# A change to a kernel

A Trainium2 kernel in Tile. Each change is traced through the code before it is run; then its result is given, and at the end why.

## The inputs

The reference program's inputs, by name, type and shape:

~~~text
L0_attn_x: float32 [16, 256, 256]
L0_attn_wq_codes: float32 [256, 2048]
L0_attn_wq_scales: float32 [8, 2048]
L0_attn_bq: float32 [2048]
L0_attn_wk_codes: float32 [256, 2048]
L0_attn_wk_scales: float32 [8, 2048]
L0_attn_bk: float32 [2048]
L0_attn_wv_codes: float32 [256, 2048]
L0_attn_wv_scales: float32 [8, 2048]
L0_attn_bv: float32 [2048]
L0_attn_wo_codes: float32 [2048, 256]
L0_attn_wo_scales: float32 [64, 256]
L0_attn_bo: float32 [256]
L0_ffn_gate_weight: float32 [64, 256]
L0_ffn_Wg: float32 [64, 176, 256]
L0_ffn_Wu: float32 [64, 176, 256]
L0_ffn_Wd: float32 [64, 256, 176]
L0_ffn_Sg: float32 [352, 256]
L0_ffn_Su: float32 [352, 256]
L0_ffn_Sd: float32 [256, 352]
~~~

## The kernel

This version passes the check below. Parts that the changes do not touch are left out, as marked.

~~~python
import math
from contextlib import ExitStack
import concourse.bass as bass
import concourse.tile as tile
from concourse import mybir
from concourse._compat import with_exitstack
from concourse.masks import make_identity, make_upper_triangular
F32 = mybir.dt.float32
F32R = mybir.dt.float32r
I32 = mybir.dt.int32
U32 = mybir.dt.uint32
AF = mybir.ActivationFunctionType
ALU = mybir.AluOpType
AX = mybir.AxisListType
PSUM = bass.MemoryType.PSUM
P = 128
B, S, D = 16, 256, 256
NH, HD = 16, 128
FEAT = NH * HD
T = B * S
NC = T // P
DC = D // P
QB = 32
HPG = 4
NPC = NH // HPG
E, M, CAP, K = 64, 176, 96, 6
NG, TG, GS = 8, 3, 8
MH = M // 2
MA, MC = 112, 64
MS = 352
EPS = 1e-5
SC = 1.0 / math.sqrt(HD)
FLOOR = -87.3
EG = 4
CG = 4
MS_CH = [(0, 128), (128, 128), (256, 96)]
RW = D + 16
ME, MW = D + 1, D + 1 + K
EWB = 7
NY = 3
EY = 44
SG0 = NC // CG // 2
LOW = 0xFFF
BARRIER = (2, 2, 0, 1, 2, 3, 2, 1)
MANT = 0x7FFFFF
@with_exitstack
def block_kernel(ctx, tc, x, wq, sq, wk, sk, wv, sv, wo, so, bqk, bv, bo, gateT, wg, wu, wd, sgT, suT, sdT, out):
# ... lines 48 to 50 left out
    dram = ctx.enter_context(tc.tile_pool(name="dram", bufs=1, space=bass.MemoryType.DRAM))
    h_d = dram.tile([T, D], F32, name="h_d")
    hT_d = dram.tile([P, NC // CG, DC, CG * P], F32, name="hT_d")
    ovT_d = dram.tile([E, T], F32, name="ovT_d")
    buf_d = dram.tile([E * CAP, RW], F32, name="buf_d")
    y_ds = [dram.tile([T, D], F32, name=f"y{i}_d") for i in range(NY)]
    def sum_rows(i, c0, c1):
        return y_ds[i].rearrange("(p c) d -> p c d", p=P)[:, c0:c1, :]
    keep = ctx.enter_context(tc.tile_pool(name="keep", bufs=1))
    lastt = keep.tile([P, E], F32, name="lastt")
    ident = keep.tile([P, P], F32, name="ident")
    eps_t = keep.tile([P, 1], F32, name="eps_t")
# ... lines 63 to 65 left out
    def behind_stored(ins, g):
        for s in stored[g].values():
            tc.add_manual_dep(
                ins.ins, s.ins.name,
                mybir.DependencyInfo(mybir.DependencyClass.Sync, mybir.DependencyReason.DATA), reason="residual in place",
            )
    def layer_stats(pool, src, n, tag, out):
        st = pool.tile([P, n, 6], F32, tag=f"{tag}st", name=f"{tag}st")
        mv = pool.tile([P, n, 2], F32, tag=f"{tag}mv", name=f"{tag}mv")
        for c in range(n):
            nc.vector.bn_stats(st[:, c, :], src[:, c, :])
            nc.vector.bn_aggr(mv[:, c, :], st[:, c, :])
            if c == 1 and n > 2:
                yield
        sd = pool.tile([P, n], F32, tag=f"{tag}sd", name=f"{tag}sd")
        rs = pool.tile([P, n], F32, tag=f"{tag}rs", name=f"{tag}rs")
# ... lines 82 to 85 left out
    def attention(split):
# ... lines 87 to 89 left out
        rc = ph0.enter_context(tc.tile_pool(name="rc" + nm_, bufs=1, side="right"))
        psm = ph0.enter_context(tc.tile_pool(name="psm" + nm_, bufs=2, side="right", space=PSUM, reuse_waits="tile"))
        rt = None
        xs = rc.tile([P, NC, D], F32, name="xs")
        wp = ph1.enter_context(tc.tile_pool(name="wp" + nm_, bufs=1))
        cp = ph1.enter_context(tc.tile_pool(name="cp" + nm_, bufs=1))
        at = ph1.enter_context(tc.tile_pool(name="at" + nm_, bufs=2))
        ps = ph1.enter_context(tc.tile_pool(name="ps" + nm_, bufs=2, space=PSUM))
        tri0 = rc.tile([P, P], F32, name="tri0")
        make_upper_triangular(nc, tri0, diag=False)
        tri = rc.tile([P, P], F32R, name="tri")
        nc.vector.tensor_copy(tri, tri0)
        ones = rc.tile([P, P], F32R, name="ones")
        nc.vector.tensor_scalar(ones, tri0, 0.0, 1.0, ALU.mult, ALU.add)
        iota = rc.tile([P, E], F32, name="iota")
        nc.gpsimd.iota(iota, [[1, E]], base=0, channel_multiplier=0, allow_small_or_imprecise_dtypes=True)
        base = rc.tile([P, E], F32, name="base")
# ... lines 107 to 109 left out
        tokid = rc.tile([P, NC], F32, name="tokid")
        nc.gpsimd.iota(tokid, [[P, NC]], base=0, channel_multiplier=1, allow_small_or_imprecise_dtypes=True)
        toki = rc.tile([P, NC], I32, name="toki")
        nc.gpsimd.iota(toki, [[1, NC]], base=0, channel_multiplier=NC)
        far = rc.tile([P, 1], F32, name="far")
        nc.gpsimd.iota(far, [[0, 1]], base=8192, channel_multiplier=8192, allow_small_or_imprecise_dtypes=True)
        nc.vector.memset(lastt, 0.0)
        run = rc.tile([P, E], F32, name="run")
        nc.vector.memset(run, 0.0)
        stage = ExitStack()
        wk2 = stage.enter_context(tc.tile_pool(name="wk2" + nm_, bufs=2, side="right"))
        NR = HPG * P // QB
        under = wk2.tile([NR, HPG * P], F32, tag="sb", name="under", bufs=2)
        nc.gpsimd.iota(under, [[1, HPG * P]], base=0, channel_multiplier=-QB, allow_small_or_imprecise_dtypes=True)
        sel = wk2.tile([NR, HPG, P], wt, name="sel", bufs=1)
        from0 = wk2.tile([NR, HPG * P], F32, tag="scale", name="from0", bufs=4)
# ... lines 126 to 129 left out
        zero = cp.tile([P, 256], F32, name="zero")
        empty = cp.tile([CAP, RW], F32, name="empty")
# ... lines 132 to 134 left out
        FW = HPG * HD
# ... lines 136 to 142 left out
        def piece_of(nm, j):
            codes, scales = views[nm]
            if nm == "wo":
                return codes[:, j * HPG : (j + 1) * HPG, :], scales[j * NR : (j + 1) * NR, :]
            return codes[:, :, j * FW : (j + 1) * FW], scales[:, j * FW : (j + 1) * FW]
        def fetch(nm, j):
            codes, scales = piece_of(nm, j)
            a, f = codes.shape[1] // 2, codes.shape[2]
            s = wk2.tile([NR, FW], F32, tag="scale", name=f"s{nm}{j}", bufs=4)[0 : scales.shape[0], 0:f]
            nc.sync.dma_start(s, scales)
            cs = []
            for i in range(2):
                c = wk2.tile([P, a, f], F32, tag="codes", name=f"c{nm}{j}_{i}", bufs=7)
                nc.sync.dma_start(c, codes[:, i * a : (i + 1) * a, :])
                cs.append(c.rearrange("p a f -> p (a f)"))
            fetched[nm, j] = cs, s
        def make_piece(nm, j, on_path):
            n, f = (HPG, D) if nm == "wo" else (DC, FW)
            ws[nm, j] = wp.tile([P, n, f], wt, tag=f"{nm}{j}", name=f"{nm}{j}")
# ... lines 162 to 164 left out
            if split:
                sr = wk2.tile([NR, FW], F32R, tag="sr", name=f"sr{nm}{j}", bufs=1)[0:r, 0:f]
                nc.scalar.copy(sr, s)
                s = sr
            for i in range(2):
                half = slice(i * FW, (i + 1) * FW)
                pb = psm.tile([P, FW], F32, tag="misc", name=f"sp{nm}{j}_{i}")
# ... lines 172 to 177 left out
                else:
                    sb = wk2.tile([P, FW], F32, tag="sb", name=f"sb{nm}{j}_{i}", bufs=2)
                    nc.scalar.copy(sb, pb)
                    nc.gpsimd.tensor_mul(w[:, half], cs[i], sb)
        with tc.manual_schedule(engines={mybir.EngineType.SP}):
# ... lines 183 to 186 left out
            bqk_t = cp.tile([P, NH, 2], F32, name="bqk_t")
            nc.scalar.dma_start(bqk_t, bqk)
            bv_t = cp.tile([P, NH], F32, name="bv_t")
# ... lines 190 to 198 left out
            bo_t = rc.tile([P, D], F32, name="bo_t")
            nc.sync.dma_start(bo_t, bo.partition_broadcast(P))
            gate_t = rc.tile([P, DC, E], F32, name="gate_t")
            last_in = nc.sync.dma_start(gate_t, gateT.rearrange("(c p) e -> p c e", p=P))
        if split:
            bits = cp.tile([P, FW], I32, name="bits")
            nc.vector.memset(bits, 0)
            sc_bits = cp.tile([P, 4, P], I32, name="sc_bits")
# ... lines 207 to 211 left out
        def parts_of(pool, shape, tag, name, bufs):
            if not split:
                return [pool.tile(shape, F32, tag=tag, name=name, bufs=bufs)]
            return [pool.tile(shape, F32R, tag=f"{tag}{i}", name=f"{name}_{i}", bufs=bufs) for i in range(2)]
        def clear_slots():
            with tc.issue_after(marks[-1].ins):
                nc.vector.memset(empty[:, 0:D], 0.0)
            slots = buf_d.rearrange("(g c j) d -> j c g d", c=CAP, j=EG)
            for j in range(EG):
                nc.sync.dma_start(slots[j], empty.unsqueeze(1).to_broadcast([CAP, E // EG, RW]))
        def clear_sums(i):
            with tc.issue_after(marks[-1].ins):
                nc.vector.memset(zero, 0.0)
            c0 = 0 if i else SG0 * CG
            nc.sync.dma_start(sum_rows(i, c0, NC), zero.unsqueeze(1).to_broadcast([P, NC - c0, D]))
        in_mv = cp.tile([P, NC, 2], F32, name="in_mv")
        in_rs = cp.tile([P, NC], F32, name="in_rs")
        in_done = [0]
        def in_stats(c0, n, finish=True):
            for c in range(c0, c0 + n):
                st = at.tile([P, 6], F32, tag="inst", name=f"inst{c}")
                nc.vector.bn_stats(st, xs[:, c, :])
                nc.vector.bn_aggr(in_mv[:, c, :], st)
            if finish:
                done = slice(in_done[0], c0 + n)
                in_done[0] = c0 + n
                nc.scalar.activation(in_rs[:, done], in_mv[:, done, 1], AF.Sqrt, bias=eps_t)
                nc.vector.reciprocal(in_rs[:, done], in_rs[:, done])
        xnT = {}
        def norm_in(b):
            xn = at.tile([P, 2, D], F32, tag="xn", name=f"xn{b}")
# ... lines 243 to 247 left out
            pt = psm.tile([P, DC, S], F32, tag="misc", name=f"xnp{b}")
# ... lines 249 to 256 left out
        def project_v(b, j, c):
            if c == 0:
                vs[b, j] = at.tile([P, 2, FW], F32, tag="v", name=f"v{b}_{j}", bufs=2)
            pv = psm.tile([P, FW], F32, tag="misc", name=f"pv{b}_{j}_{c}")
            terms = [(x, dc) for dc in range(DC) for x in xnT[b]]
            for i, (x, dc) in enumerate(terms):
                nc.tensor.matmul(
                    pv, lhsT=x[:, dc, c * P : (c + 1) * P], rhs=ws["wv", j][:, dc, :],
                    start=i == 0, stop=i == len(terms) - 1,
                )
            nc.scalar.copy(vs[b, j][:, c, :], pv)
        qks, pexp, pT, oT = {}, {}, {}, {}
        marks = []
        def project_qk(b, h):
            j, o = h // HPG, (h % HPG) * HD
            pq = ps.tile([P, 2, S], F32, tag="qk", name=f"pq{b}_{h}")
            for m, w in enumerate((ws["wq", j], ws["wk", j])):
                terms = [(x, dc) for dc in range(DC) for x in xnT[b]]
                for i, (x, dc) in enumerate(terms):
                    nc.tensor.matmul(
                        pq[:, m, :], lhsT=w[:, dc, o : o + HD], rhs=x[:, dc, :],
                        start=i == 0, stop=i == len(terms) - 1,
                    )
            qk = at.tile([P, 2, S], F32, tag="qk", name=f"qk{b}_{h}", bufs=3)
            marks[0:] = [nc.vector.tensor_tensor(qk, pq, bqk_t[:, h, :].unsqueeze(2).to_broadcast([P, 2, S]), ALU.add)]
            qks[b, h] = qk
        def scores(b, h):
            qk = qks.pop((b, h))
            sc = ps.tile([P, 2, S], F32, tag="sc", name=f"sc{b}_{h}")
            for c in range(2):
                nc.tensor.matmul(sc[:, c, :], lhsT=qk[:, 0, c * P : (c + 1) * P], rhs=qk[:, 1, :], start=True, stop=True)
            nm = at.tile([P, 2], F32, tag="nm", name=f"nm{b}_{h}")
            nc.vector.tensor_reduce(nm, sc, AX.X, ALU.max, negate=True)
            nms = at.tile([P, 2], F32, tag="nms", name=f"nms{b}_{h}")
            nc.vector.tensor_scalar_mul(nms, nm, SC)
            pe = at.tile([P, 2, S], F32, tag="pe", name=f"pe{b}_{h}", bufs=3)
            ssum = at.tile([P, 2], F32, tag="ssum", name=f"ssum{b}_{h}")
# ... lines 294 to 297 left out
            rs = at.tile([P, 2], F32, tag="rsum", name=f"rsum{b}_{h}")
# ... lines 299 to 302 left out
        def turn(b, h):
            pe = pexp.pop((b, h))
            pt = ps.tile([P, 2, S], F32, tag="pt", name=f"pt{b}_{h}", bufs=1)
            for kc in range(2):
                for c in range(2):
                    nc.tensor.transpose(pt[:, kc, c * P : (c + 1) * P], pe[:, c, kc * P : (kc + 1) * P], ident)
            pT[b, h] = at.tile([P, 2, S], F32, tag="pT", name=f"pT{b}_{h}")
            nc.scalar.copy(pT[b, h], pt)
        def weigh(b, h):
# ... lines 312 to 315 left out
            po = ps.tile([P, S], F32, tag="o", name=f"po{b}_{h}", bufs=1)
# ... lines 317 to 324 left out
        def project_out(b):
            g = b // 2
            if b % 2 == 0:
                att[g] = rt.tile([P, CG, D], F32, tag="att", name=f"att{g}", bufs=1)
            o = oT.pop(b)
            for c in range(2):
                pp = psm.tile([P, D], F32, tag="misc", name=f"pp{b}_{c}")
                terms = [(x, h) for h in range(NH) for x in o]
                for i, (x, h) in enumerate(terms):
                    nc.tensor.matmul(
                        pp, lhsT=x[:, h, c * P : (c + 1) * P], rhs=ws["wo", h // HPG][:, h % HPG, :],
                        start=i == 0, stop=i == len(terms) - 1,
                    )
                nc.vector.tensor_tensor(att[g][:, (b % 2) * 2 + c, :], pp, bo_t, ALU.add)
        def last_tokens():
            pl = psm.tile([E, P], F32, tag="misc", name="lastp")
            nc.tensor.transpose(pl, lastt, ident)
            lf = rt.tile([E, 1], F32, name="lf")
            nc.vector.tensor_reduce(lf, pl, AX.X, ALU.max)
            li = rt.tile([E, 1], I32, name="li")
            nc.vector.tensor_copy(li, lf)
            hl = rt.tile([E, D], F32, name="hl")
# ... lines 347 to 353 left out
        def put_last():
            ins = nc.gpsimd.dma_start(buf_d.rearrange("(g c j) d -> g c j d", c=CAP, j=EG)[:, CAP - 1, :, 0:D], hls[0])
            tc.declare_no_dep(ins.ins, group="scatter" + nm_, reason="the scatters fill no last slot")
            tc.add_to_no_dep_group("scatter" + nm_, ins.ins)
        def route(c0, n):
# ... lines 359 to 362 left out
            def halves():
                for c in range(0, n, 2):
                    yield range(c, c + 2)
            def tile_of(*shape, dt=F32, tag, bufs=1):
                t = rt.tile([P, CG * shape[0], *shape[1:]], dt, tag=tag, name=f"{tag}{c0}", bufs=bufs)
                return t[:, 0 : n * shape[0]]
            a = att[g][:, c1 : c1 + n, :]
            out = []
# ... lines 371 to 391 left out
            for cs in halves():
                for c in cs:
                    nc.vector.tensor_scalar(
                        h[:, c, 0:D], x1[:, c, :], mv[:, c, 0:1], rs[:, c : c + 1], ALU.subtract, ALU.mult
                    )
                if fine and cs[0] == 0:
                    yield
            nc.gpsimd.dma_start(h_d.rearrange("(c p) d -> p c d", p=P)[:, c0 : c0 + n, :], h[:, :, 0:D])
# ... lines 400 to 402 left out
            hT = rt.tile([P, DC, CG * P], F32, tag="hT", name=f"hT{c0}")[:, :, 0 : n * P]
            for dc in range(DC):
                pt = psm.tile([P, n * P], F32, tag="misc", name=f"hp{c0}_{dc}")
# ... lines 406 to 410 left out
            pl = psm.tile([P, n, E], F32, tag="misc", name=f"pl{c0}")
# ... lines 412 to 481 left out
            nc.vector.tensor_tensor(mk, mkf, oh4[:, :, 1, :], ALU.subtract)
            if not final:
                yield
            runs = rt.tile([P, CG + 1, E], F32R, tag="runs", name=f"runs{c0}")
            nc.vector.tensor_copy(runs[:, 0, :], run)
            for c in range(n):
# ... lines 488 to 490 left out
                )
                if fine and c == 1:
                    yield
            nc.vector.tensor_copy(run, runs[:, n, :].bitcast(F32))
            pp = psm.tile([P, n, E], F32, tag="misc", name=f"pos{c0}")
# ... lines 496 to 524 left out
            ov = tile_of(1, 8, tag="ov")
            nc.vector.tensor_scalar(ov, sv, 0.0, far, ALU.is_equal, ALU.mult)
            si = tile_of(1, 8, dt=I32, tag="si", bufs=2)
            nc.vector.scalar_tensor_tensor(si, ov, -1.0, sv, ALU.add, ALU.add)
            for c in range(n):
                for k in range(K):
                    ins = nc.gpsimd.indirect_dma_start(
                        out=buf_d[:, :],
                        out_offset=bass.IndirectOffsetOnAxis(ap=si[:, c, k : k + 1], axis=0),
                        in_=h[:, c, :], in_offset=None,
                        bounds_check=E * CAP - 1, oob_is_err=False,
                    )
                    tc.declare_no_dep(ins.ins, group="scatter" + nm_, reason="no two write one row within the bound")
                    tc.add_to_no_dep_group("scatter" + nm_, ins.ins)
            if final:
                put_last()
            yield
            wov = tile_of(1, E, tag="z")
            nc.vector.tensor_tensor(wov, mkf, low, ALU.subtract)
            nc.vector.tensor_tensor(ez, ez, zr.unsqueeze(2).to_broadcast([P, n, E]), ALU.mult)
            nc.vector.tensor_tensor(wov, wov, ez, ALU.mult)
            pt = psm.tile([E, n * P], F32, tag="misc", name=f"wovp{c0}")
            for c in range(n):
                nc.tensor.transpose(pt[:, c * P : (c + 1) * P], wov[:, c, :], ident)
            yield
            ovT = rt.tile([P, DC, CG * P], F32, tag="hT", name=f"ovT{c0}")[0:E, 0, 0 : n * P]
            nc.scalar.copy(ovT, pt)
            nc.scalar.dma_start(ovT_d[:, c0 * P : (c0 + n) * P], ovT)
        def check_codes(n):
            todo = [(nm, j, i) for nm in views for j in range(NPC) for i in range(2)]
            if chks:
                with tc.issue_after(marks[-1].ins):
                    nc.vector.tensor_tensor(bits, bits, chks.pop(), ALU.bitwise_or)
            if n < len(todo):
                nm, j, i = todo[n]
                codes = piece_of(nm, j)[0]
                a = codes.shape[1] // 2
                t = rt.tile([P, a, codes.shape[2]], F32, tag="chk", name=f"chk{nm}{j}_{i}")
                nc.sync.dma_start(t, codes[:, i * a : (i + 1) * a, :])
                chks.append(t.rearrange("p a f -> p (a f)").bitcast(I32))
        chks = []
        def find_bits():
            nc.vector.tensor_scalar(bits, bits, LOW, None, ALU.bitwise_and)
            nc.vector.tensor_scalar(sc_bits, sc_bits, MANT, None, ALU.bitwise_and)
            f2 = cp.tile([P, 2], F32, name="f2")
            nc.vector.tensor_reduce(f2[:, 0:1], bits, AX.X, ALU.max)
            nc.vector.tensor_reduce(f2[:, 1:2], sc_bits.rearrange("p a b -> p (a b)"), AX.X, ALU.max)
            f1 = cp.tile([P, 1], F32, name="f1")
            nc.vector.tensor_reduce(f1, f2, AX.X, ALU.max)
            pf = psm.tile([1, P], F32, tag="misc", name="pf")
            nc.tensor.transpose(pf, f1, ident)
            ff = cp.tile([1, 1], F32, name="ff")
            nc.vector.tensor_reduce(ff, pf, AX.X, ALU.max)
            flag = keep.tile([1, 1], I32, name="flag")
            nc.vector.tensor_scalar_min(flag, ff, 1.0)
            return flag
        flag = None
        in_stats(0, 2)
        norm_in(0)
        for nm in first:
            make_piece(nm, 0, True)
        for c in range(2):
            project_v(0, 0, c)
        steps = [(b, h) for b in range(B) for h in range(NH)]
        n = len(steps)
        routing = []
        for i in range(n + 4):
            if i < n:
                b, h = steps[i]
                if later and later[0][0] == i:
                    make_piece(*later.pop(0)[1:], False)
                    if not later:
                        stage.close()
                        rt = ph0.enter_context(
                            tc.tile_pool(name="rt" + nm_, bufs=1, side="right", reuse_waits="tile")
                        )
                if 2 <= i < 8 or 18 <= i < 10 + NC:
                    with tc.issue_after(marks[0].ins):
                        in_stats(i if i < 8 else i - 10, 1, i in (7, 9 + NC))
                if i == 20:
                    clear_slots()
                if i in (28, 40, 60):
                    clear_sums((28, 40, 60).index(i))
                if h == 10 and b + 1 < B:
                    norm_in(b + 1)
                project_qk(b, h)
            if 1 <= i <= n:
                scores(*steps[i - 1])
            if i < n and i % 2 == 0 and i + HPG < n:
                bb, hh = steps[i + HPG]
                project_v(bb, hh // HPG, (i % HPG) // 2)
            if 2 <= i <= n + 1:
                turn(*steps[i - 2])
            if i >= 4 and i % NH == 3:
                bb = i // NH - 1
                project_out(bb)
                if bb == B - 2:
                    routing.append(route(2 * bb, 2))
                elif bb % 2 == 1 and bb < B - 1:
                    routing.append(route(2 * bb - 2, CG))
            if 3 <= i <= n + 2:
                weigh(*steps[i - 3])
            if routing and next(routing[0], 0) == 0:
                routing.pop(0)
            if split and i >= 88 and i % 4 == 0:
                check_codes((i - 88) // 4)
            if split and i == 232:
                with tc.issue_after(marks[0].ins):
                    flag = find_bits()
        for r in routing:
            for _ in r:
                pass
        ph1.close()
        return flag, route(NC - 2, 2), ph0
    def ffn(nm_, last_route, ph0):
        EN = mybir.EngineType
        ph2, ph3, ph4, ph6 = ExitStack(), ExitStack(), ExitStack(), ExitStack()
        cp = ph2.enter_context(tc.tile_pool(name="cp2" + nm_, bufs=1, reuse_waits="tile"))
        ep = ph2.enter_context(tc.tile_pool(name="ep" + nm_, bufs=2, reuse_waits="tile"))
        ewp = ph3.enter_context(tc.tile_pool(name="ewp" + nm_, bufs=EWB - 1, reuse_waits="tile"))
        ps = ph2.enter_context(tc.tile_pool(name="ps2" + nm_, bufs=2, space=PSUM, reuse_waits="tile"))
        eids = cp.tile([CAP, E], F32, name="eids")
        nc.gpsimd.iota(eids, [[1, E]], base=0, channel_multiplier=0, allow_small_or_imprecise_dtypes=True)
        last = cp.tile([CAP, 1], F32, name="last")
        nc.gpsimd.iota(last, [[0, 1]], base=0, channel_multiplier=1, allow_small_or_imprecise_dtypes=True)
        nc.vector.tensor_scalar(last, last, float(CAP - 1), None, ALU.is_equal)
        ol = cp.tile([P, D], F32, name="ol")
        sg_t = cp.tile([P, DC, MS], F32, name="sg_t")
        nc.sync.dma_start(sg_t, sgT.rearrange("(c p) m -> p c m", p=P))
        su_t = cp.tile([P, DC, MS], F32, name="su_t")
        nc.sync.dma_start(su_t, suT.rearrange("(c p) m -> p c m", p=P))
        sd_t = cp.tile([P, len(MS_CH), D], F32, name="sd_t")
        for i, (m0, m) in enumerate(MS_CH):
            nc.sync.dma_start(sd_t[0:m, i, :], sdT[m0 : m0 + m, :])
        hTs, aTs, gus = {}, {}, {}
        def load_h(g):
            hTs[g] = ep.tile([P, DC, CG * P], F32, tag="hT", name=f"hs{g}")
            nc.scalar.dma_start(hTs[g], hT_d[:, g])
        def shared_in(g, i, ws=(0, 1)):
            m0, m = MS_CH[i]
            for w in ws:
                w = (sg_t, su_t)[w]
                pg = ps.tile([P, CG * P], F32, tag="a", name=f"sp{g}_{i}", bufs=4)
                for dc in range(DC):
                    nc.tensor.matmul(
                        pg[0:m, :], lhsT=w[:, dc, m0 : m0 + m], rhs=hTs[g][:, dc, :], start=dc == 0, stop=dc == DC - 1
                    )
                gus.setdefault((g, i), []).append(pg)
        def shared_act(g, i):
            m = MS_CH[i][1]
            if i == 0:
                aTs[g] = ep.tile([P, len(MS_CH), CG * P], F32, tag="aT", name=f"aT{g}")
            pg, pu = gus.pop((g, i))
            sg = ep.tile([P, CG * P], F32, tag="ssg", name=f"ssg{g}_{i}")
            nc.scalar.activation(sg[0:m, :], pg[0:m, :], AF.Silu)
            nc.vector.tensor_mul(aTs[g][0:m, i, :], sg[0:m, :], pu[0:m, :])
        def shared_out(po, g, c, start, stop):
            for i, (m0, m) in enumerate(MS_CH):
                nc.tensor.matmul(
                    po, lhsT=aTs[g][0:m, i, c * P : (c + 1) * P], rhs=sd_t[0:m, i, :],
                    start=start and i == 0, stop=stop and i == len(MS_CH) - 1,
                )
        ss = {}
        def shared_put(g, c):
            if c == 0:
                ss[g] = ep.tile([P, CG, D], F32, tag="ssg2", name=f"s{g}", bufs=1)
            s = ss[g]
            po = ps.tile([P, 2, D], F32, tag="o", name=f"so{g}_{c}")
            for i in range(2):
                shared_out(po[:, i, :], g, c + i, True, True)
            nc.scalar.copy(s[:, c : c + 2, :], po)
            if c and g < SG0:
                nc.scalar.dma_start(sum_rows(0, g * CG, (g + 1) * CG), s)
        NG_ = E // EG
        wts, bns, bTs, cws, wcs, toks, acts, obs = {}, {}, {}, {}, {}, {}, {}, {}
        tiles = [0]
        def group_tile(name):
            tiles[0] += 1
            pool = ewp if tiles[0] % EWB else ewp2
            return pool.tile([P, EG * (2 * DC * M + D) + EG // 2 * D], F32, tag="w", name=name)
        def load_group(g, qs=range(EG // 2)):
            if g not in wts:
                t = group_tile(f"w{g}")
                n = 2 * EG * DC * M
                wts[g] = (
                    t[:, 0:n].rearrange("p (w e c m) -> p w e c m", w=2, e=EG, c=DC),
                    t[0:MA, n : n + EG * D].rearrange("p (e d) -> p e d", e=EG),
                    t[:, n + EG * D :].rearrange("p (q d) -> p q d", q=EG // 2),
                )
            w, wa, wc = wts[g]
            j0, j1 = EG // 2 * min(qs), EG // 2 * (max(qs) + 1)
            e0, e1 = g * EG + j0, g * EG + j1
            for i, v in enumerate((wg, wu)):
                nc.sync.dma_start(w[:, i, j0:j1], v[:, e0:e1])
            nc.sync.dma_start(wa[0:MH, j0:j1], wd[:, e0:e1, 0, :])
            nc.sync.dma_start(wa[MH:MA, j0:j1], wd[0 : MA - MH, e0:e1, 1, :])
            for i in range(2):
                nc.sync.dma_start(
                    wc[i * MC : (i + 1) * MC, min(qs) : max(qs) + 1],
                    wd[MA - MH : MH, e0:e1, 1, :].rearrange("p (q i) d -> p i q d", i=2)[:, i],
                )
        def shared_steps():
            late = []
            for g in range(SG0):
                for i in range(len(MS_CH)):
                    shared_in(g, i, (0,))
                    yield
                    shared_in(g, i, (1,))
                    for f in late:
                        f()
                    late = [lambda g=g, i=i: shared_act(g, i)]
                    if i == 0 and 1 <= g < SG0 - 1:
                        load_h(g + 1)
                    yield
                    if i == 1 and g >= 1:
                        for c in range(0, CG, 2):
                            shared_put(g - 1, c)
                            yield
            shared_act(SG0 - 1, len(MS_CH) - 1)
            yield
            for c in range(0, CG, 2):
                shared_put(SG0 - 1, c)
        with tc.manual_schedule(engines={EN.PE, EN.DVE, EN.Activation, EN.SP}):
            load_h(0)
            load_h(1)
            for g in range(EWB - 1):
                load_group(g)
            sh = shared_steps()
            for fill in BARRIER:
                for _ in range(fill):
                    next(sh)
                next(last_route, None)
            for _ in last_route:
                next(sh, None)
            for _ in sh:
                pass
        ph0.close()
        ewp2 = ph3.enter_context(tc.tile_pool(name="ewp2" + nm_, bufs=1, reuse_waits="tile"))
        xp = ph4.enter_context(tc.tile_pool(name="xp" + nm_, bufs=2, side="right", reuse_waits="tile"))
        pst = ph6.enter_context(tc.tile_pool(name="pst" + nm_, bufs=2, side="right", space=PSUM, reuse_waits="tile"))
        def load_buf(g, q):
            bns[g] = xp.tile([CAP, EG, RW], F32, tag="bn", name=f"bn{g}", bufs=5)
            q.dma_start(bns[g], buf_d.rearrange("(g c j) d -> g c j d", j=EG, c=CAP)[g])
        def slot_weights(g):
            bn = bns[g]
            eq = xp.tile([CAP, EG, K], F32, tag="eq", name=f"eq{g}")
            nc.vector.tensor_tensor(
                eq, bn[:, :, ME : ME + K],
                eids[:, g * EG : (g + 1) * EG].unsqueeze(2).to_broadcast([CAP, EG, K]), ALU.is_equal,
            )
            nc.vector.tensor_tensor(eq, eq, bn[:, :, MW : MW + K], ALU.mult)
            wcs[g] = xp.tile([CAP, EG], F32, tag="wc", name=f"wc{g}")
            nc.vector.tensor_reduce(wcs[g], eq, AX.X, ALU.add)
            nc.vector.tensor_scalar_add(wcs[g], wcs[g], last[:, 0:1])
            toks[g] = xp.tile([CAP, EG], I32, tag="tok", name=f"tok{g}", bufs=5)
            nc.vector.tensor_copy(toks[g], bn[:, :, D].bitcast(I32))
        def rows_turn(e):
            bn, j = bns[e // EG], e % EG
            pt = pst.tile([P, DC, CAP], F32, tag="t", name=f"bp{e}")
            for dc in range(DC):
                nc.tensor.transpose(pt[:, dc, :], bn[:, j, dc * P : (dc + 1) * P], ident[0:CAP, 0:CAP])
            bTs[e] = xp.tile([P, DC, CAP], F32, tag="bT", name=f"bT{e}", bufs=3)
            nc.vector.tensor_copy(bTs[e], pt)
        def join_rest(e):
            cws[e] = xp.tile([P, DC, 2 * MC], F32, tag="cw", name=f"cw{e}", bufs=4)
            nc.vector.tensor_copy(
                cws[e].rearrange("p c (w m) -> p w c m", w=2), wts[e // EG][0][:, :, e % EG, :, MA:M]
            )
        def expert_in(e):
            g, j = e // EG, e % EG
            bT, w, cw = bTs.pop(e), wts[g][0], cws.pop(e)
            pg = ps.tile([P, 3, CAP], F32, tag="a", name=f"pg{e}", bufs=4)
            for out, ls in (
                (pg[0:MA, 0, :], [w[:, 0, j, dc, 0:MA] for dc in range(DC)]),
                (pg[:, 2, :], [cw[:, dc, :] for dc in range(DC)]),
                (pg[0:MA, 1, :], [w[:, 1, j, dc, 0:MA] for dc in range(DC)]),
            ):
                for dc in range(DC):
                    nc.tensor.matmul(out, lhsT=ls[dc], rhs=bT[:, dc, :], start=dc == 0, stop=dc == DC - 1)
            half = slice(e % 2 * MC, (e % 2 + 1) * MC)
            sg = xp.tile([P, 2, CAP], F32, tag="sg", name=f"sg{e}")
            nc.scalar.activation(sg[0:MA, 0, :], pg[0:MA, 0, :], AF.Silu)
            nc.scalar.activation(sg[half, 1, :], pg[0:MC, 2, :], AF.Silu)
            return sg, pg, half
        def expert_mul(e, sg, pg, half):
            acts[e] = xp.tile([P, 2, CAP], F32, tag="act", name=f"act{e}", bufs=4)
            nc.vector.tensor_mul(acts[e][half, 1, :], sg[half, 1, :], pg[MC:P, 2, :])
            nc.vector.tensor_mul(acts[e][0:MA, 0, :], sg[0:MA, 0, :], pg[0:MA, 1, :])
        def experts_out(q):
            es = (2 * q, 2 * q + 1)
            g = es[0] // EG
            if es[0] % EG == 0:
                obs[g] = xp.tile([CAP, EG, D], F32, tag="ob", name=f"ob{g}", bufs=3)
            a = [acts.pop(e) for e in es]
            po = [ps.tile([CAP, D], F32, tag="o", name=f"eo{e}") for e in es]
            for i, e in enumerate(es):
                nc.tensor.matmul(po[i], lhsT=a[i][0:MA, 0, :], rhs=wts[g][1][:, e % EG, :], start=True, stop=False)
            for i in range(2):
                half = slice(i * MC, (i + 1) * MC)
                nc.tensor.matmul(
                    po[i], lhsT=a[i][half, 1, :], rhs=wts[g][2][half, q % (EG // 2), :], start=False, stop=True
                )
            for i, e in enumerate(es):
                j = e % EG
                nc.scalar.mul(obs[g][:, j, :], po[i], wcs[g][:, j : j + 1])
                nc.gpsimd.indirect_dma_start(
                    out=y_ds[e % (NY if e < EY else 2)][:, :],
                    out_offset=bass.IndirectOffsetOnAxis(ap=toks[g][:, j : j + 1], axis=0),
                    in_=obs[g][:, j, :], in_offset=None,
                    bounds_check=T - 1, oob_is_err=False, compute_op=ALU.add,
                )
            if es[1] % EG == EG - 1:
                nc.scalar.dma_start(ol[g * EG : (g + 1) * EG, :], obs[g][CAP - 1 : CAP, :, :])
        G = SG0 + 1
        ends = [0, G, 1, 2, G + 1, 3, SG0, G + 2]
        pieces = {0: (G + 1, 1), 1: (G + 1, 2), 2: (G + 2, 0), 3: (G + 2, 1), 4: (G + 2, 2)}
        direct = (1, 3, 5)
        ys, ovTs, stat = {}, {}, {}
        Y, V = CG * D, CG * P
        H = V // 2
        def place(t, at, g, i):
            ys.setdefault(g, {})[i] = t[:, at : at + Y].rearrange("p (c d) -> p c d", d=D)
        def load_sum(g, i):
            nc.sync.dma_start(ys[g][i], sum_rows(i, g * CG, (g + 1) * CG))
        def load_ov(t, at, g):
            ovTs[g] = t[:, at : at + H]
            for i in range(2):
                nc.sync.dma_start(ovTs[g][i * E : (i + 1) * E], ovT_d[:, g * V + i * H : g * V + (i + 1) * H])
        def load_early(k):
            t = group_tile(f"y{k}")
            for n in range(4):
                if k < 2:
                    place(t, n * Y, ends[4 * k + n], 2)
                    load_sum(ends[4 * k + n], 2)
                else:
                    place(t, n * Y, ends[2 * (k - 2) + n // 2], n % 2)
            load_ov(t, 4 * Y, ends[k])
        with tc.manual_schedule():
            for g in range(5):
                load_buf(g, nc.gpsimd)
            load_group(EWB - 1)
            join_rest(0)
            join_rest(1)
            rows_turn(0)
            rows_turn(1)
            slot_weights(0)
            load_h(SG0)
            load_h(G)
            for q in range(E // 2 + 1):
                todo = []
                for e in (2 * q, 2 * q + 1):
                    if e + 2 < E:
                        rows_turn(e + 2)
                    if e < E:
                        todo.append((e, *expert_in(e)))
                        if len(todo) == 1:
                            expert_mul(*todo[0])
                if q in (12, 16, 20):
                    shared_in(SG0, (q - 12) // 4)
                if q == E // 2:
                    shared_in(G, 0)
                if q >= 1:
                    experts_out(q - 1)
                if q < E // 2:
                    expert_mul(*todo[1])
                if q + 1 < E // 2:
                    join_rest(2 * q + 2)
                    join_rest(2 * q + 3)
                if q in (13, 17, 21):
                    shared_act(SG0, (q - 13) // 4)
                    if q == 21:
                        load_h(G + 1)
                if q in (23, 27):
                    shared_put(SG0, (q - 23) // 2)
                g, k = divmod(q, EG // 2)
                if k == 1 and g + 1 < NG_:
                    slot_weights(g + 1)
                if g >= 1:
                    if k == 0 and g + 4 < NG_:
                        load_buf(g + 4, nc.scalar)
                    if g + EWB - 1 < NG_:
                        load_group(g + EWB - 1, (k,))
                    elif k == 0 and g + EWB - 1 - NG_ < 6:
                        load_early(g + EWB - 1 - NG_)
            ph6.close()
            ph5, ph7 = ExitStack(), ExitStack()
            yp = ph5.enter_context(tc.tile_pool(name="yp" + nm_, bufs=2, reuse_waits="tile"))
            pso = ph7.enter_context(tc.tile_pool(name="pso" + nm_, bufs=2, side="right", space=PSUM, reuse_waits="tile"))
            def put_out(n):
                g = ends[n]
                po = [p_.tile([P, 2, D], F32, tag="o", name=f"ov{g}_{i}") for i, p_ in enumerate((ps, pso))]
                for i in range(2):
                    if g > SG0:
                        for c in range(2):
                            shared_out(po[c][:, i, :], g, 2 * c + i, True, False)
                    for c in range(2):
                        rows = slice(c * E, (c + 1) * E)
                        nc.tensor.matmul(
                            po[c][:, i, :], lhsT=ovTs[g][rows, i * P : (i + 1) * P], rhs=ol[rows], start=g <= SG0, stop=True
                        )
                def add(c):
                    y = ys[g][0 if n in direct else 2][:, 2 * c : 2 * c + 2, :]
                    return lambda: nc.vector.tensor_tensor(y, y, po[c], ALU.add)
                return [add(c) for c in range(2)]
            def sum_y(n):
                y = ys[ends[n]]
                nc.gpsimd.tensor_add(y[0], y[0], y[1])
                if n in direct:
                    nc.gpsimd.tensor_add(y[0], y[0], y[2])
            def take_stats(n, c, m):
                g = ends[n]
                y = ys[g][0][:, c : c + m, :]
                if n not in direct:
                    nc.vector.tensor_add(y, y, ys[g][2][:, c : c + m, :])
                st = yp.tile([P, m, 6], F32, tag=f"st{m}", name=f"st{g}_{c}")
                mv = yp.tile([P, m, 2], F32, tag=f"mv{m}", name=f"mv{g}_{c}")
                for i in range(m):
                    nc.vector.bn_stats(st[:, i, :], y[:, i, :])
                    nc.vector.bn_aggr(mv[:, i, :], st[:, i, :])
                stat[g, c] = mv
            def take_root(n, c, m):
                g = ends[n]
                rs = yp.tile([P, m], F32, tag=f"rs{m}", name=f"rs{g}_{c}")
                nc.scalar.activation(rs, stat[g, c][:, :, 1], AF.Sqrt, bias=eps_t)
                stat[g, c] = rs, stat[g, c]
            def factors(n, c, m, eng):
                g = ends[n]
                rs, mv = stat.pop((g, c))
                nc.vector.reciprocal(rs, rs)
                nb = yp.tile([P, m], F32, tag=f"nb{m}", name=f"nb{g}_{c}")
                nc.vector.tensor_scalar(nb, rs, -1.0, None, ALU.mult)
                eng.tensor_tensor(nb, nb, mv[:, :, 0], ALU.mult)
                return rs, nb
            def scale(y, c, m, rs, nb):
                for i in range(m):
                    nc.scalar.activation(
                        y[:, c + i, :], y[:, c + i, :], AF.Identity, bias=nb[:, i : i + 1], scale=rs[:, i : i + 1]
                    )
            nt, last = len(ends), ends[-1]
            t = xp.tile([P, EG * RW], F32, tag="bn", name="yv", bufs=5)
            for i, g in enumerate(ends[6:]):
                load_ov(t, i * H, g)
            nc.sync.dma_start(ol[E:P], ol[0:E])
            nc.gpsimd.tensor_add(ys[SG0][2], ys[SG0][2], ss[SG0])
            for g in ends:
                for i in range(2):
                    load_sum(g, i)
            t = xp.tile([P, EG * RW], F32, tag="bn", name="xl", bufs=5)
            xl = t[:, 0:Y].rearrange("p (c d) -> p c d", d=D)
            behind_stored(nc.sync.dma_start(xl, out_v[:, last * CG : (last + 1) * CG, :]), last)
            shared_in(G, 1)
            shared_act(G, 0)
            shared_in(G, 2)
            shared_act(G, 1)
            load_h(G + 2)
            shared_in(G + 1, 0)
            shared_act(G, 2)
            sum_y(0)
            act = (G + 1, 0)
            for n, g in enumerate(ends):
                add = put_out(n)
                if n in pieces:
                    shared_in(*pieces[n])
                if n:
                    scale(ys[ends[n - 1]][0], 0, CG, *factors(n - 1, 0, CG, nc.gpsimd))
                if n + 1 < nt:
                    sum_y(n + 1)
                if n:
                    h = ends[n - 1]
                    behind_stored(
                        nc.gpsimd.dma_start(out_v[:, h * CG : (h + 1) * CG, :], ys[h][0], accum_op=ALU.add), h
                    )
                if n + 1 == nt:
                    break
                for f in add:
                    f()
                take_stats(n, 0, CG)
                if act:
                    shared_act(*act)
                act = pieces.get(n)
                if n == max(pieces):
                    shared_act(*act)
                    act = None
                take_root(n, 0, CG)
            y = ys[last][0]
            outs = (nc.sync, nc.scalar)
            for f, c in zip(add, (0, 2)):
                f()
                take_stats(n, c, 2)
                take_root(n, c, 2)
                rs, nb = factors(n, c, 2, nc.vector)
                if c == 0:
                    scale(y, 0, 2, rs, nb)
                    nc.gpsimd.tensor_add(y[:, 0:2, :], y[:, 0:2, :], xl[:, 0:2, :])
                    nc.sync.dma_start(out_v[:, last * CG : last * CG + 2, :], y[:, 0:2, :])
                    continue
                scale(y, 2, 1, rs, nb)
                nc.vector.tensor_scalar(y[:, 3, :], y[:, 3, :], rs[:, 1:2], nb[:, 1:2], ALU.mult, ALU.add)
                for i in (3, 2):
                    nc.vector.tensor_add(y[:, i, :], y[:, i, :], xl[:, i, :])
                    outs[i % 2].dma_start(out_v[:, last * CG + i, :], y[:, i, :])
            ph7.close()
            ph5.close()
            ph4.close()
            ph3.close()
            ph2.close()
    flag, r, ph0 = attention(True)
    ffn("a", r, ph0)
    more = nc.values_load(flag[0:1, 0:1], min_val=0, max_val=1)
    with tc.If(more != 0):
        _, r, ph0 = attention(False)
        ffn("b", r, ph0)
def kernel(**inputs):
    import numpy as np
    import concourse.bacc as bacc
    from concourse.bass_utils import run_bass_kernel_spmd
    a = {k: np.asarray(v) for k, v in inputs.items()}
    A, F = "L0_attn_", "L0_ffn_"
    def experts_in(w):
        return w.reshape(E, M, DC, P).transpose(3, 0, 2, 1)
    arrays = {
        "x": a[A + "x"].reshape(T, D),
        "wq": a[A + "wq_codes"], "sq": a[A + "wq_scales"],
        "wk": a[A + "wk_codes"], "sk": a[A + "wk_scales"],
        "wv": a[A + "wv_codes"], "sv": a[A + "wv_scales"],
        "wo": a[A + "wo_codes"], "so": a[A + "wo_scales"],
        "bqk": np.stack([a[A + "bq"].reshape(NH, HD).T, a[A + "bk"].reshape(NH, HD).T], axis=2),
        "bv": a[A + "bv"].reshape(NH, HD).T,
        "bo": a[A + "bo"],
        "gateT": a[F + "gate_weight"].T,
        "wg": experts_in(a[F + "Wg"]),
        "wu": experts_in(a[F + "Wu"]),
        "wd": a[F + "Wd"].reshape(E, D, 2, MH).transpose(3, 0, 2, 1),
# ... lines 1058 to 1061 left out
    args = [
        nc.dram_tensor(k, v.shape, mybir.dt.from_np(v.dtype), kind="ExternalInput").ap() for k, v in arrays.items()
    ]
    args.append(nc.dram_tensor("out", (T, D), F32, kind="ExternalOutput").ap())
    with tile.TileContext(nc) as tc:
        block_kernel(tc, *args)
    r = run_bass_kernel_spmd(nc, [arrays], core_ids=[0])
    return r.results[0]["out"].reshape(B, S, D)
~~~

## The check

Each version is built for the chip and then run in the instruction-level simulator with its race detector on. The run must end, and the outputs must be finite and agree with the reference within bounds. A version can fail by a data race, a semaphore race, a deadlock, NaN or inf, wrong values, a read of memory that it has not written, or a refusal by the build. The simulator fills memory that was never written with NaN and refuses most reads of bytes that still belong to an earlier tile. Tile gives a tile its slot at its first write; tiles of one tag take their slots in the order in which the code first writes them, while other ready work may be reordered; a deadlock over slots is found when the kernel is built.

## Change 1, to the kernel above

~~~diff
--- before.py
+++ after.py
@@ -672,7 +672,7 @@
                 gus.setdefault((g, i), []).append(pg)
         def shared_act(g, i):
             m = MS_CH[i][1]
-            if i == 0:
+            if i == 0 and g not in aTs:
                 aTs[g] = ep.tile([P, len(MS_CH), CG * P], F32, tag="aT", name=f"aT{g}")
             pg, pu = gus.pop((g, i))
             sg = ep.tile([P, CG * P], F32, tag="ssg", name=f"ssg{g}_{i}")
@@ -836,7 +836,7 @@
             if es[1] % EG == EG - 1:
                 nc.scalar.dma_start(ol[g * EG : (g + 1) * EG, :], obs[g][CAP - 1 : CAP, :, :])
         G = SG0 + 1
-        ends = [0, G, 1, 2, G + 1, 3, SG0, G + 2]
+        ends = [0, 1, 2, 3, SG0, G, G + 1, G + 2]
         pieces = {0: (G + 1, 1), 1: (G + 1, 2), 2: (G + 2, 0), 3: (G + 2, 1), 4: (G + 2, 2)}
         direct = (1, 3, 5)
         ys, ovTs, stat = {}, {}, {}
@@ -852,6 +852,9 @@
                 nc.sync.dma_start(ovTs[g][i * E : (i + 1) * E], ovT_d[:, g * V + i * H : g * V + (i + 1) * H])
         def load_early(k):
             t = group_tile(f"y{k}")
+            if k == 6:
+                aTs[G + 2] = t[:, 0 : len(MS_CH) * V].rearrange("p (i s) -> p i s", s=V)
+                return
             for n in range(4):
                 if k < 2:
                     place(t, n * Y, ends[4 * k + n], 2)
@@ -904,7 +907,7 @@
                         load_buf(g + 4, nc.scalar)
                     if g + EWB - 1 < NG_:
                         load_group(g + EWB - 1, (k,))
-                    elif k == 0 and g + EWB - 1 - NG_ < 6:
+                    elif k == 1 or g == NG_:
                         load_early(g + EWB - 1 - NG_)
             ph6.close()
             ph5, ph7 = ExitStack(), ExitStack()
~~~

### Trace

1. The diff, in order.
 - `shared_act`: `ep` tag "aT" (bufs 2) is allocated only when `g not in aTs`.
 - `ends` becomes [0,1,2,3,4,5,6,7] (SG0=4, G=5), which reorders `ys`, `ovTs` and `put_out`.
 - `load_early(6)` takes a seventh "w" tile, y6, and makes a view of it `aTs[7]`.
 - The loop calls `load_early` at `k == 1`, and also at `g == NG_` (q=32).

2. Why is extra storage wanted? aT5 is now read by `shared_out` at n=5, aT6 at n=6 and aT7 at n=7. The first write for group 7 is `shared_act(7,0)` at n=3 (from `pieces[2]`). On the two-slot "aT" tag that write would wait for aT5's last read at n=5. It would sit in DVE order ahead of adds that PE progress needs, which is a cycle. With the guard, group 7 uses y6. Groups 0 to 6 still allocate: aT5 replaces aT3, aT6 replaces aT4, and aT4 is finished by `shared_put` at q=27. No cycle is left on this tag.

3. Does the view fit? A "w" tile has 4*(2*2*176+256)+2*256 = 4352 columns. The view takes 3*512 = 1536 and becomes [128,3,512]. `V` is assigned before `load_early` is called. Writes go to `aTs[g][0:m, i, :]` with m = 128, 128, 96, and `shared_out` reads the same `0:m` rows in columns up to 512. Dtype stays F32 and the start partition 0, so operand legality matches the former aT tile, and no unwritten row is read.

4. Which slot does y6 get? `tiles` counts w0..w15 as 1..16 and y0..y6 as 17..23. Numbers 7, 14 and 21 go to `ewp2` (w6, w13, y4). In `ewp` the order is w0-w5, w7-w12, w14, w15, y0-y3, y5, y6. With six slots, y0 follows w9, y3 follows w12, y5 follows w14 and y6 follows w15. The last reader of w15 is `experts_out(31)` at q=32, placed in the body before `load_early(6)`. The first write of y6 is the n=3 `tensor_mul`, far later in every queue, and the release waits only on earlier work. y5 is first written at q=31, so tag order holds, with no circular wait.

5. Do the shifted loads still find slots and complete data? `load_early(0..5)` now runs at q=21,23,...,31. At q=21 w9 is long free (`experts_out(19)` ran at q=20). At q=29 y4 needs w13, finished by `experts_out(27)` at q=28. At q=31 y5 needs w14, finished by `experts_out(29)` at q=30.
 For contents, k<2 reads `y_ds[2]`. Its last writer is e=41 (41%3=2, below EY=44), issued in `experts_out(20)` at q=21, before the call in the same body. The new point therefore includes every addition, and the tracked DRAM dependence makes SP wait for completion, as the Trainium skill's DMA page requires of a dependent read. At q=20 the old call preceded e=41; the move is on the safe side.
 Does `elif` misfire for g<10? There `g + EWB - 1 < NG_` takes the first branch. For g=10..15 with k=0 nothing runs. At q=32 g=16 gives 6, returning early before `ends[...]` indexing.

6. Is every group placed? k=0,1 place index 2 of groups 0-3 and 4-7. k=2..5 place indices 0 and 1 of pairs (0,1),(2,3),(4,5),(6,7). `load_ov` covers ends[0..5], ending at column 4096+256=4352 exactly, and the "yv" tile covers ends[6:]. `ys[SG0][2]` exists when `ss[SG0]` is added. Positions 1, 3 and 5 in `direct` are used alike in `sum_y`, `add` and `take_stats`, whatever group sits there.

7. Are the activations complete when read? aT5: pieces 0, 1, 2 come before the loop or n=0. aT6: piece 0 at n=0, then n=1 and n=2; read at n=6. aT7: n=3, then both remaining at n=4; read at n=7. `shared_in` order, the "hT" loads and the four-slot PSUM tag "a" are untouched. PSUM groups in `put_out` remain sequential per bank: half i=0 closes before i=1 starts, so the bit clearing of `first_mm` over the bank, stated by the Trainium skill's PSUM page, harms no open sum.

8. `last` is still group 7, so `xl` and the final stores keep their rows. `stat`, `stored` and `behind_stored` are keyed by group, and n walks each once.

9. Nothing printed fails. The riskiest access is the DVE write of aT7 into y6 over w15's old slot; it is closed by `experts_out(31)` preceding it and the tile release that waits on that. The forecast is a pass.

Verdict before the run: it passes the check (chance of passing: 88 in 100).

### Result

The version passed the check. It also gave the right result on a Trainium2 chip.

## Why change 1 passed

A near version deadlocked:

~~~text
DeadlockException: Deadlock detected!
Tile aT7_17175 (needed by I-17178, InstTensorTensor from kernel.py::680) is waiting for a slot of tag 'aT' of pool 'epa' (bufs=2); all of that tag's slots are held by aT5_17003, aT6_17055.
Tile sp7_2_17190 (needed by I-17191, InstMatmult from kernel.py::669) is waiting for a slot of tag 'a' of pool 'ps2a' (bufs=4); all of that tag's slots are held by sp7_0_17109, sp7_1_17147, sp7_1_17150, sp7_2_17187.
If the tiles on a line above must be live at the same time, raise bufs= for their tag or give some of them another tag.
  line 1069, in kernel: with tile.TileContext(nc) as tc:
~~~

From that version to this one:

~~~diff
--- before.py
+++ after.py
@@ -908,5 +908,5 @@
                     if g + EWB - 1 < NG_:
                         load_group(g + EWB - 1, (k,))
-                    elif k == 1:
+                    elif k == 1 or g == NG_:
                         load_early(g + EWB - 1 - NG_)
             ph6.close()
~~~

The place most likely to break is group 7's activation tile. With `ends` in plain order, aT5 is last read at n=5 and aT6 at n=6, while `shared_act(7, 0)` writes group 7's tile at n=3. Tag "aT" has two slots.

The line that keeps it right is `elif k == 1 or g == NG_:`. At q=32, g=16 and k=0, so only the second term calls `load_early(6)`. That sets `aTs[G + 2]` to a view of y6, and `g not in aTs` then skips the "aT" allocation. y6 takes w15's slot, last read by `experts_out(31)` earlier in the same trip.

The near version has `elif k == 1:` alone, so `load_early(6)` never runs. Its message shows the result: aT7 waits for a slot held by aT5 and aT6. The other line closes the cycle: the second matmul group of `shared_in(7, 2)`, sp7_2_17190, waits on PSUM tag 'a', whose four slots await the aT7 multiply on DVE or `shared_act` work held up behind it. PE stands at n=4 and never reaches the n=5 read that frees aT5.

The deciding rule, that a tile waits for a free slot of its tag, comes from the message and the code. The kernel before the change read aT5 at n=1, so two slots sufficed there.

The trace in hindsight. Step 2 decided it, naming aT5, n=3, n=5 and two slots; step 4 confirmed the y6 slot.

Step 2 is false in "ahead of adds that PE progress needs". `put_out(5)` needs the slots of n=3, whose adds precede `shared_act(7, 0)` on DVE. The message names PSUM tag 'a' instead, with four slots full at n=4.

The recounts of steps 3, 4, 5 and 6 hold: 4352 columns, y6 after w15, e=41 at q=21, 4096+256. Step 8 leans on `stored`, whose filling is among left-out lines. The pass and the chip run settle the doubts about y6's contents for this input.

To carry over. When the order of final reads is changed, count for each tag how many tiles are live between first write and last read, and check that the call meant to supply an extra tile is really reached on the last loop trip.
